# Pacing and placement of the routed-row sends on the Pool queue, from the steady batches to the end of the attention phase

A Trainium2 kernel in raw Bass, reviewed for correctness before it was run.

## The reference

~~~python
import numpy as np
import jax
import jax.numpy as jnp
def _softmax(x, axis=-1):
    return jax.nn.softmax(x, axis=axis)
def _gelu(x):
    return jax.nn.gelu(x, approximate=True)
def _silu(x):
    return jax.nn.silu(x)
def _sigmoid(x):
    return jax.nn.sigmoid(x)
def _layernorm(x, axis=-1, eps=1e-05):
    m = jnp.mean(x, axis=axis, keepdims=True)
    v = jnp.var(x, axis=axis, keepdims=True)
    return (x - m) / jnp.sqrt(v + eps)
def _scatter_add(tgt, idx, src, axis=0):
    return tgt.at[idx].add(src)
def _segment_sum(src, seg, n):
    return jax.ops.segment_sum(src, seg, n)
kernel_name = 'mk_adaln_d1_jaxref_r4_25defa'
def setup_inputs(seed: int=0):
    np.random.seed(seed)
    _w = jnp.asarray
    def _L0_attn_setup():
        import jax, jax.numpy as jnp
        import numpy as np
        B, S, D = (2, 512, 256)
        H = 16
        HD = D // H
        WINDOW = 128
        SCALE = HD ** (-0.5)
        def _local_mask(seq_len):
            idx = jnp.arange(seq_len)
            band = jnp.abs(idx[:, None] - idx[None, :]) <= WINDOW // 2
            return jnp.where(band, 0.0, -jnp.inf).astype(jnp.float32)
        key = jax.random.key(seed)
        ks = jax.random.split(key, 5)
        x = jax.random.normal(ks[0], (B, S, D), dtype=jnp.float32)
        w_qkv = jax.random.normal(ks[1], (D, 3 * D), dtype=jnp.float32) * D ** (-0.5)
        b_qkv = jax.random.normal(ks[2], (3 * D,), dtype=jnp.float32) * 0.02
        w_out = jax.random.normal(ks[3], (D, D), dtype=jnp.float32) * D ** (-0.5)
        b_out = jax.random.normal(ks[4], (D,), dtype=jnp.float32) * 0.02
        return {'x': x, 'w_qkv': w_qkv, 'b_qkv': b_qkv, 'w_out': w_out, 'b_out': b_out}
    _L0_attn_in = _L0_attn_setup()
    def _L0_ffn_setup():
        import jax, jax.numpy as jnp
        import numpy as np
        B, S, H, I = (2, 512, 256, 128)
        E, K, G, TG = (64, 8, 8, 4)
        SCALE = 2.5
        CAP = 256
        key = jax.random.key(seed)
        ks = jax.random.split(key, 6)
        hidden_states = jax.random.normal(ks[0], (B, S, H), jnp.float32)
        gate_w = jax.random.normal(ks[1], (E, H), jnp.float32) * 0.02
        gate_bias = jax.random.normal(ks[2], (E,), jnp.float32) * 0.02
        w_gate = jax.random.normal(ks[3], (E, H, I), jnp.float32) * (1.0 / np.sqrt(H))
        w_up = jax.random.normal(ks[4], (E, H, I), jnp.float32) * (1.0 / np.sqrt(H))
        w_down = jax.random.normal(ks[5], (E, I, H), jnp.float32) * (1.0 / np.sqrt(I))
        return {'hidden_states': hidden_states, 'gate_w': gate_w, 'gate_bias': gate_bias, 'w_gate': w_gate, 'w_up': w_up, 'w_down': w_down}
    _L0_ffn_in = _L0_ffn_setup()
    _L0_c = _w((lambda *s: np.random.randn(*s).astype(np.float32) * 0.05)(8, 256))
    _L0_wmod = _w((lambda *s: np.random.randn(*s).astype(np.float32) * 0.05)(256, 6 * 256) * 256 ** (-0.5))
    _d = {'L0_attn_x': _L0_attn_in['x'], 'L0_attn_w_qkv': _L0_attn_in['w_qkv'], 'L0_attn_b_qkv': _L0_attn_in['b_qkv'], 'L0_attn_w_out': _L0_attn_in['w_out'], 'L0_attn_b_out': _L0_attn_in['b_out'], 'L0_ffn_gate_w': _L0_ffn_in['gate_w'], 'L0_ffn_gate_bias': _L0_ffn_in['gate_bias'], 'L0_ffn_w_gate': _L0_ffn_in['w_gate'], 'L0_ffn_w_up': _L0_ffn_in['w_up'], 'L0_ffn_w_down': _L0_ffn_in['w_down'], 'L0_c': _L0_c, 'L0_wmod': _L0_wmod}
    _x0 = _d['L0_attn_x']
    _d['L0_attn_x'] = jax.random.normal(jax.random.fold_in(jax.random.key(seed), 1), (8, 512, 256), dtype=_x0.dtype)
    del _x0
    return _d
def reference(L0_attn_x, L0_attn_w_qkv, L0_attn_b_qkv, L0_attn_w_out, L0_attn_b_out, L0_ffn_gate_w, L0_ffn_gate_bias, L0_ffn_w_gate, L0_ffn_w_up, L0_ffn_w_down, L0_c, L0_wmod):
    def _L0_attn_ref(x, w_qkv, b_qkv, w_out, b_out):
        import jax, jax.numpy as jnp
        import numpy as np
        B, S, D = (2, 512, 256)
        H = 16
        HD = D // H
        WINDOW = 128
        SCALE = HD ** (-0.5)
        def _local_mask(seq_len):
            idx = jnp.arange(seq_len)
            band = jnp.abs(idx[:, None] - idx[None, :]) <= WINDOW // 2
            return jnp.where(band, 0.0, -jnp.inf).astype(jnp.float32)
        b, s, _ = x.shape
        qkv = x @ w_qkv + b_qkv
        qkv = qkv.reshape(b, s, 3, H, HD).transpose(2, 0, 3, 1, 4)
        q, k, v = (qkv[0], qkv[1], qkv[2])
        mask = _local_mask(s)
        scores = jnp.einsum('bhqd,bhkd->bhqk', q, k) * SCALE + mask
        attn = jax.nn.softmax(scores, axis=-1)
        out = jnp.einsum('bhqk,bhkd->bhqd', attn, v)
        out = out.transpose(0, 2, 1, 3).reshape(b, s, D)
        return out @ w_out + b_out
    def _L0_ffn_ref(hidden_states, gate_w, gate_bias, w_gate, w_up, w_down):
        import jax, jax.numpy as jnp
        import numpy as np
        B, S, H, I = (2, 512, 256, 128)
        E, K, G, TG = (64, 8, 8, 4)
        SCALE = 2.5
        CAP = 256
        b, s, h = hidden_states.shape
        x = hidden_states.reshape(-1, h)
        n = x.shape[0]
        logits = x.astype(jnp.float32) @ gate_w.astype(jnp.float32).T
        scores = jax.nn.sigmoid(logits)
        sfc = scores + gate_bias[None, :]
        group_scores = jax.lax.top_k(sfc.reshape(n, G, E // G), 2)[0].sum(-1)
        gidx = jax.lax.top_k(group_scores, TG)[1]
        gmask = jnp.zeros((n, G), bool).at[jnp.arange(n)[:, None], gidx].set(True)
        smask = jnp.repeat(gmask, E // G, axis=1)
        tmp = jnp.where(smask, sfc, -jnp.inf)
        topk_idx = jax.lax.top_k(tmp, K)[1]
        topk_w = jnp.take_along_axis(scores, topk_idx, axis=1)
        topk_w = topk_w / (topk_w.sum(-1, keepdims=True) + 1e-20)
        topk_w = topk_w * SCALE
        e = topk_idx.reshape(-1)
        token = jnp.repeat(jnp.arange(n), K)
        oh = jax.nn.one_hot(e, E, dtype=jnp.int32)
        pos = jnp.take_along_axis(jnp.cumsum(oh, 0) - 1, e[:, None], 1)[:, 0]
        valid = pos < CAP
        pos_c = jnp.where(valid, pos, CAP)
        buf = jnp.zeros((E, CAP + 1, h), x.dtype).at[e, pos_c].set(x[token])[:, :CAP]
        g = jnp.einsum('ech,ehi->eci', buf, w_gate)
        u = jnp.einsum('ech,ehi->eci', buf, w_up)
        y = jnp.einsum('eci,eih->ech', jax.nn.silu(g) * u, w_down)
        y_slots = y[e, jnp.minimum(pos, CAP - 1)]
        w_slot = topk_w.reshape(-1) * valid.astype(topk_w.dtype)
        out = jnp.zeros((n, h), jnp.float32).at[token].add(y_slots * w_slot[:, None])
        return out.reshape(b, s, h)
    x = L0_attn_x
    mod = (_silu(L0_c) @ L0_wmod).reshape(L0_c.shape[0], 6, 1, -1)
    sa, ca, ga, sb, cb, gb = (mod[:, 0], mod[:, 1], mod[:, 2], mod[:, 3], mod[:, 4], mod[:, 5])
    ga = (2 * (ga >= 0) - 1) * jnp.maximum(jnp.abs(ga), 0.25)
    gb = (2 * (gb >= 0) - 1) * jnp.maximum(jnp.abs(gb), 0.25)
    h = _layernorm(x, axis=-1) * (1 + ca) + sa
    x = x + ga * _L0_attn_ref(h, L0_attn_w_qkv, L0_attn_b_qkv, L0_attn_w_out, L0_attn_b_out)
    h = _layernorm(x, axis=-1) * (1 + cb) + sb
    x = x + gb * _L0_ffn_ref(h, L0_ffn_gate_w, L0_ffn_gate_bias, L0_ffn_w_gate, L0_ffn_w_up, L0_ffn_w_down)
    return x
_drawn_inputs = setup_inputs
def setup_inputs(seed=0):
    import zlib
    import numpy as np
    out = dict(_drawn_inputs(seed))
    spreads = {}
    factors = {'L0_attn_b_qkv': 4.962, 'L0_attn_b_out': 5.555}
    for name, (base, spread) in spreads.items():
        noise = np.random.default_rng([zlib.crc32(name.encode()), seed]).standard_normal(out[name].shape)
        drawn = base * np.exp(spread * noise) if base else spread * noise
        out[name] = jnp.asarray(drawn.astype(out[name].dtype))
    for name, factor in factors.items():
        out[name] = (out[name] * factor).astype(out[name].dtype)
    return out
~~~

## The kernel before

This version passed the check below.

Parts that the change does not touch are left out, as marked.

~~~python
from contextlib import ExitStack
import concourse.bass as bass
from concourse import mybir
F32 = mybir.dt.float32
BF16 = mybir.dt.bfloat16
F16 = mybir.dt.float16
I32 = mybir.dt.int32
I16 = mybir.dt.int16
U32 = mybir.dt.uint32
ALU = mybir.AluOpType
ACT = mybir.ActivationFunctionType
AX_X = mybir.AxisListType.X
P = 128
B, S, D = 8, 512, 256
H, HD, BAND = 16, 16, 64
E, K, G, TG = 64, 8, 8, 4
CAP, I = 256, 128
N = B * S
T = S // P
C = D // P
U = T + 1
KW = S + 2 * BAND
QUADS, HQ = H // 4, 4
SLOTS = QUADS * U
EG = E // G
SCALE = float(HD) ** -0.5
EPS = 1e-5
ROUTE_SCALE = 2.5
HW = D + E + 4
IDCOL = D + E
SLOTROWS = E * CAP
BEHIND = float(1 << 19)
NEG = -1e30
TAKEN = -3e38
PAIRS = [(0, 0), (0, 1), (1, 0), (1, 1), (0, 2), (2, 0)]
MROW = len(PAIRS) * HD
KROWS = MROW + 2
NPT = 4
TURN = (0, 2, 1, 3)
PER = dict(
    xn=T, mcol=1, stats=T, aggr=T, rstd=4, hTp=C, hT=C, proj=4, part=12, sub=8, vp=3, v=3, Sp=8 * QUADS, smax=2 * 8 * QUADS, m2=2 * QUADS, mTp=QUADS, mT=QUADS, STp=10 * QUADS,
    exp=10 * QUADS, pv=10 * QUADS, oTs=QUADS, oTp=QUADS, rec=QUADS, on=QUADS,
    onTp=C, onT=C, op=2, t1=2, x1=2, xs=1, stats2=T, aggr2=T + 2, rstd2=2, h2=2 * T, h2Tp=C, h2T=C,
    lg=1, ex=1, route=38, pre=T + 1, idc=1, cntp=1, key=2, near=T,
    qk_ld=192, qk_ld1=192, mrow_ld=64, c_ld=32, x1_st=16,
)
AT = dict(
# ... lines 48 to 59 left out
    zero=(3,),
)
BEHIND_IT = dict(
    onT=(2, 3),
    op=(4, 6),
    x1=(4, 6),
    x1_store=(14,),
    xs=(10,),
    stats2=(5, 6),
    c_rstd=(5, 6),
    norm2=(6, 8),
    h2T=(9, 10),
    lg=(11,),
    route=(11, 12, 13, 14, 14, 15, 16, 17, 17, 18, 19, 22),
    cnt=(20,),
    key=(21,),
)
LAST_BUT_ONE = dict(
    onT=(2, 3),
    op=(4, 5),
    x1=(4, 5),
    x1_store=(11,),
    xs=(10,),
    stats2=(4, 5),
    c_rstd=(5, 5),
    norm2=(6, 7),
    h2T=(8, 10),
    lg=(11,),
    route=(11, 12, 13, 13, 13, 14, 14, 15, 15, 16, 17, 18),
    cnt=(19,),
    key=(17,),
)
LAST_BUT_TWO = dict(
    onT=(2, 3),
    op=(4, 5),
    x1=(4, 5),
    x1_store=(10,),
    xs=(8,),
    stats2=(4, 6),
    c_rstd=(5, 6),
    norm2=(7, 8),
    h2T=(9, 9),
    lg=(10,),
    route=(10, 11, 11, 11, 12, 12, 13, 13, 13, 14, 15, 16),
    cnt=(16,),
    key=(17,),
)
SECOND = dict(
    load_x=(0,),
    stats=(0, 0),
    a_rstd=(3,),
    a_norm=(2,),
    a_mod=(2,),
    hT=(3, 4),
    proj=(5, 5, 8, 8),
    sub=(6, 6, 7, 7, 9, 9, 10, 10),
    part=(5, 5, 6, 6, 7, 7, 8, 8, 9, 9, 10, 10),
    store=(8, 8, 11, 11),
    stack=(9, 14),
    v=(13, 14, 15),
)
def in_turn(bt, n, per):
    if bt.b > 1:
        return divmod(n, per)
    half, r = divmod(n, 2 * per)
    k, j = divmod(r, 2)
    return 2 * half + j, k
def steps(name, now, slot):
    for b, table, where in ((now.b + 1, SECOND if now.b == 0 else AT, slot), (now.b + 2, AT, slot - SLOTS)):
        for k, s in enumerate(table[name] if b < B else ()):
            if s == where:
                yield batch(b), k
def at(name, slot):
    return [k for k, s in enumerate(AT[name]) if s == slot]
def behind(name, now, slot):
    for b, where in ((now.b - 2, slot + SLOTS), (now.b - 1, slot)):
        table = BEHIND_IT if b < B - 3 else LAST_BUT_TWO if b == B - 3 else LAST_BUT_ONE
        for k, s in enumerate(table[name] if b >= 0 else ()):
            if s == where:
                yield batch(b), k
TWO_SENDS = (3, 4, 5, 7, 9, 10, 12, 13, 14, 16, 18, 19)
FIRST_SEND = BEHIND_IT["key"][0] + 1
SENDS = {slot: 1 + (slot % SLOTS in TWO_SENDS) for slot in range(FIRST_SEND, FIRST_SEND + SLOTS)}
assert sum(SENDS.values()) == T * K
SENDS_OF = [SENDS] * B
SENDS_OF[B - 4] = {slot: 2 for slot in range(FIRST_SEND, FIRST_SEND + T * K // 2)}
LATE_SEND = LAST_BUT_TWO["key"][0] + 1
SENDS_OF[B - 3] = {slot: 2 for slot in range(LATE_SEND, LATE_SEND + T * K // 2)}
SENDS_OF[B - 2] = {slot: 2 for slot in range(max(LATE_SEND + T * K // 2 - SLOTS, LAST_BUT_ONE["key"][0] + 1), SLOTS)}
SENDS_OF[B - 1] = {}
def sends(now, slot):
    for b, where in ((now.b - 3, slot + 2 * SLOTS), (now.b - 2, slot + SLOTS), (now.b - 1, slot)):
        if b >= 0 and where in SENDS_OF[b]:
            first = sum(n for s, n in SENDS_OF[b].items() if s < where)
            yield batch(b), range(first, min(first + SENDS_OF[b][where], T * K))
HALVES = (slice(0, T // 2), slice(T // 2, T))
ROUTE_PARTS = [0, 3, 7, 11, 14, 17, 20, 23, 27, 31, 32, 36, 38]
class Batch:
    def __init__(self, b, half, par):
        self.b, self.half, self.par = b, half, par
def batch(b):
    return Batch(b, b // 2, b % 2)
def build(nc, x, w_qkv, b_qkv, w_out, b_out, gate_w, gate_bias, w_gate, w_up, w_down, c, wmod, out):
    with ExitStack() as ctx:
        sems = {name: ctx.enter_context(nc.semaphore("s_" + name)) for name in PER}
        def sem(name):
            return ctx.enter_context(nc.semaphore(name))
        def ps(name, n=512):
            return ctx.enter_context(nc.psum_tensor(name, [P, n], F32))
        def dram(name, shape, dt=F32):
            return nc.dram_tensor(name, shape, dt, kind="Internal").ap()
        def hold(eng, s, v):
            if not isinstance(v, int):
                eng.compute_val(v)
                eng.wait_ge(s_const, NCONST)
            eng.wait_ge(s, v)
        def need(eng, s, v):
            if not isinstance(v, int) or v > 0:
                eng.wait_ge(s, v)
        def after(eng, name, bt, k, apart=False):
            v = bt.b * PER[name] + k
            if isinstance(v, int) and v <= 0:
                return
            if apart or eng is nc.sync or eng is nc.gpsimd:
                hold(eng, sems[name], v)
            else:
                eng.wait_ge(sems[name], v)
        def parts_stored(eng, b, j):
            if b >= 0:
                eng.wait_ge(parts_st[j], 16 * (b + 1))
        def part_made(eng, bt, j, k):
            order = 6 * (j // 2) + 2 * k + j % 2 if bt.b <= 1 else 3 * j + k
            after(eng, "part", bt, order + 1)
        s_par = sem("params_loaded")
        s_cin = sem("c_loaded")
        s_wm1 = sem("wmod_of_first_norm_loaded")
        s_wm2 = sem("rest_of_wmod_loaded")
        s_wq = sem("projection_weights_loaded")
        s_const = sem("constants_made")
        s_pe0 = sem("start_products")
        s_v0 = sem("start_vector_steps")
        s_a0 = sem("start_scalar_steps")
        s_ones = sem("rows_of_ones_loaded")
        s_mod_st = sem("mod_rows_stored")
        s_zero = sem("accumulators_zeroed")
        parts_st = [sem(f"parts_stored{j}") for j in range(4)]
        x_ld = [sem("x_loaded_even"), sem("x_loaded_odd")]
        sent = [sem("rows_sent_even"), sem("rows_sent_odd")]
        s_blank = sem("blank_rows_made")
        s_blank_st = sem("blank_rows_stored")
        s_ix2 = sem("operand_constants")
        s_v1 = sem("gate_steps")
        s_fg = sem("gate_rows_loaded")
        s_bo = sem("out_bias_steps")
        def sbt(stack, name, shape, dt=F32):
            return stack.enter_context(nc.sbuf_tensor(name, shape, dt))
        ident = sbt(ctx, "ident", [P, P])
        ACCROWS = N + CAP
        ZCOLS = ACCROWS * D // B // P // 2
        bS = [ps("scores0"), ps("scores1")]
        bST = [ps("scoresT0"), ps("scoresT1")]
        bO = ps("outT")
        bT = ps("turns")
        bA = ps("stageA")
        bC = ps("stageC")
        parts_d = [dram(f"parts_d{i}", [2, 3, D, S], BF16) for i in range(2)]
        mod_d = dram("mod_d", [B, 5, D])
        slots_d = dram("slots_d", [SLOTROWS, HW])
        acc_d = [dram(f"acc_d{i}", [ACCROWS, D]) for i in range(3)]
        att = ExitStack()
        sb = lambda name, shape, dt=F32: sbt(att, name, shape, dt)
        zero = sb("zero", [P, ZCOLS])
        identb = sb("identb", [P, P], BF16)
        onesb = sb("onesb", [P, P], BF16)
        before = sb("before", [P, P], BF16)
        ones64 = sb("ones64", [P, P], BF16)
        enum = sb("enum", [1, T * E], BF16)
        mask = sb("mask", [P, 3, 2 * P], BF16)
        lowerg = sb("lowerg", [P, G, G])
        token = sb("token", [P, N // P], I32)
        half_c = sb("half_c", [P, T])
        wqkv = sb("wqkv", [P, C, 3 * D])
        wo = sb("wo", [P, C, D])
        bqk = sb("bqk", [P, 4])
        bvc = sb("bvc", [P, C])
        bo = sb("bo", [P, D])
        gwT = sb("gwT", [P, C, E])
        gb = sb("gbias", [P, E])
        silT = sb("silT", [P, C, B])
        modT = sb("modT", [P, B, 4])
        xt = sb("xt", [P, T, D])
        xn = sb("xn", [P, T, D])
        stats = sb("stats", [P, T, 6])
        mv = sb("mv", [P, T, 2])
        ve = sb("ve", [P, T])
        rs = sb("rs", [P, T])
        nmean = sb("nmean", [P, T])
        mcol = sb("mcol", [P, 4])
        hT = sb("hT", [P, C, KW])
        parts = sb("parts", [P, 4, 3, S], BF16)
        Qs, Ks, Va = [], [], []
        for i in range(2):
            Qs.append(sb(f"Qs{i}", [P, H, S], BF16))
            Ks.append(sb(f"Ks{i}", [P, H, KW], BF16))
            Va.append(sb(f"Va{i}", [P, U, H, 32]))
        junk = sb("junk", [P, 2, 2 * P], BF16)
        mrowmax = sb("mrowmax", [P, HQ, T])
        M2 = sb("M2", [P, P], BF16)
        MT = sb("MT", [32, P], BF16)
        PT = [sb(f"PT{i}", [P, 2, 2 * P]) for i in range(NPT)]
        OTs = sb("OTs", [P, S])
        rec = sb("rec", [P, T, HQ])
        on = sb("on", [P, T, D])
        onT = sb("onT", [P, C, S])
        xc = sb("xc", [P, T, D])
        mr = sb("mr", [P, 4, D])
        bo3 = sb("bo3", [P, 2, D], BF16)
        x1 = sb("x1", [P, T, D])
        stats2 = sb("stats2", [P, T, 6])
        mv2 = sb("mv2", [P, T, 2])
        ve2 = sb("ve2", [P, T])
        rs2 = sb("rs2", [P, T])
        H2 = [sb(f"H2_{i}", [P, T, HW]) for i in range(2)]
        dest = [sb(f"dest{i}", [P, T, K], U32) for i in range(2)]
        blank = sb("blank", [P, 2, 4, HW])
        key = sb("key", [P, T, E])
        near = sb("near", [P, T, K])
        h2T = onT
        ex = sb("ex", [P, T * E])
        sc = sb("sc", [P, T * E])
        sfc = sb("sfc", [P, T * G, EG])
        tmp = sb("tmp", [P, T * G, EG])
        rep = sb("rep", [P, T * G, EG])
        pairs = sb("pairs", [P, 6, T * G, 4])
        gs = sb("gs", [P, 4, T * G])
        cmp1 = sb("cmp1", [P, T, G, G])
        cmp2 = sb("cmp2", [P, T, G, G])
        top8 = sb("top8", [P, T, 8])
        selb = sb("selb", [P, T * E], BF16)
        wsum = sb("wsum", [P, 3, T])
        Spre = sb("Spre", [P, T + 1, E], BF16)
        minus = sb("minus", [P, 2, P], BF16)
        bvw = rep[:, :, :].rearrange("p g e -> p (g e)").rearrange("p (c n) -> p c n", c=C)
        wm = Qs[1][:, 0:2 * B - 4, :].rearrange("p h n -> p (h n)").bitcast(F32).rearrange("p (c n) -> p c n", c=C)
        gw = on[0:E, 0, :]
        cin = xc[0:B, 0, :]
        sil = x1[0:B, 0:3, :]
        gates = onT[0:B, :, :].rearrange("b i (k d) -> b i k d", k=2)
        att.close()
        moe = ExitStack()
        sb = lambda name, shape, dt=F32: sbt(moe, name, shape, dt)
        NW, NX, NY = 36, 12, 6
        WEIGHTS_BEHIND = 19
        sb("beyond_parameters", [P, 7656])
        wgu, wd = [], []
        for i in range(NW):
            wgu.append(sb(f"wgu{i}", [P, 2, C, I]))
            wd.append(sb(f"wd{i}", [P, D]))
        xg = [sb(f"xg{i}", [P, 2, HW]) for i in range(NX)]
        xgT = [sb(f"xgT{i}", [P, C, CAP]) for i in range(2)]
        sg = [sb(f"sg{i}", [P, CAP]) for i in range(2)]
        hm = [sb(f"hm{i}", [P, CAP]) for i in range(2)]
# ... lines 322 to 327 left out
        NF = 8
# ... lines 329 to 343 left out
        ACC = [e % 3 if e < 54 else e % 2 for e in range(E)]
        NCONST = 29
        NSET = 4
        BLANKS = 32
        BLANK_AT = {0: [0, 0, 1, 1, 2, 2, 3, 4, 5, 14, 15, 16, 17, 18], 1: [0, 1, 2, 3, 4, 5, 6, 7, 8, 13, 14, 15]}
        BLANKS_FIRST = BLANKS - sum(len(v) for v in BLANK_AT.values())
        FILLS = {3: [0, 1], 4: [2, 3], 0: [4, 5], 1: [6, 7], 2: []}
        LATE = dict(onT=(bA, bST[0]), op=(bST[1], bO), h2T=(bA, bST[0]), lg=(bC, bS[0]), cnt=(bT, bS[1]))
        LATE_ROUTE = PER["route"] - 2 * (T // 2)
# ... lines 353 to 356 left out
        FIRST = (bS[0], bS[1], bST[0], bST[1])
# ... lines 358 to 379 left out
        def _(sp):
# ... lines 381 to 443 left out
            def body(prev, now, nxt):
                for slot in range(SLOTS):
                    g, u = divmod(slot, U)
                    for bt, _ in steps("load_x", now, slot):
# ... lines 448 to 492 left out
            def load_f2():
                rows_added(sp, max(e for e in range(E) if ACC[e] == 2))
                for b in range(B):
                    sp.dma_start(f2[b][:], acc_d[2][b * S:(b + 1) * S, :].rearrange("(p t) d -> p t d", p=P)
# ... lines 497 to 508 left out
                load_slots(e)
            for e in range(E):
                if NX <= e + 8 < E:
                    load_slots(e + 8)
                if e + NW < E:
                    sp.wait_ge(mo["yp"], e + 1)
                    load_w(slice(e + NW, e + NW + 1), e)
                if e == E - 5:
                    load_f2()
            sp.dma_start(fg[:], mod_d[:, 4, :].unsqueeze(0).to_broadcast([P, B, D])).then_inc(s_fg, 16)
            for e in range(E - NY, E):
                rows_added(sp, e)
            def load_f(i, n):
                for k in range(2):
                    sp.dma_start(fa[n][:, k], acc_d[k][0:N, :].rearrange("(b p t) d -> b p t d", b=B, p=P)[i]
                                 .rearrange("o p t d -> p (o t) d")).then_inc(mo["f_ld"][n], 16)
            def store_f(i, n):
                sp.dma_start(out[i].rearrange("o (p t) d -> p (o t) d", p=P), fa[n][:, 0]).then_inc(mo["f_st"], 16)
            for b in range(B):
                if b >= NF:
                    sp.wait_ge(mo["f_st"], 16 * (b - NF + 1))
                load_f(slice(b, b + 1), b % NF)
                if b >= NF - 1:
                    sp.wait_ge(mo["fsum"], 3 * (b - NF + 2))
                    store_f(slice(b - NF + 1, b - NF + 2), (b + 1) % NF)
            for b in range(B - NF + 1, B):
                sp.wait_ge(mo["fsum"], 3 * (b + 1))
                store_f(slice(b, b + 1), b % NF)
            sp.wait_ge(mo["f_st"], 16 * B)
        @block.gpsimd
        def _(pool):
            gp = nc.gpsimd
            n = [0]
            last_slot = pool.to_reg(SLOTROWS - 1)
            last_acc = pool.to_reg(ACCROWS - 1)
            def const(ins):
                ins.then_inc(s_const, 1)
                n[0] += 1
                pool.wait_ge(s_const, n[0])
            const(gp.memset(half_c[:], -0.5))
            const(gp.memset(ident[:], 0.0))
            const(gp.affine_select(out=ident[:], in_=ident[:], compare_op=ALU.not_equal, fill=1.0, base=0,
                                   pattern=[[-1, P]], channel_multiplier=1))
            const(gp.tensor_copy(identb[:], ident[:]))
            const(gp.tensor_scalar(minus[:, 0, :], ident[:], -1.0 / SCALE, None, ALU.mult))
            const(gp.tensor_scalar(minus[:, 1, :], ident[:], -1.0, None, ALU.mult))
            pool.wait_ge(s_blank, 1)
            gp.iota(blank[:, :, :, IDCOL].bitcast(I32), pattern=[[P, 2], [0, 4]], base=N, channel_multiplier=1).then_inc(s_blank, 1)
            def a_rstd(bt):
                after(pool, "aggr", bt, T)
                after(pool, "xn", bt, 0)
                gp.tensor_scalar(ve[:], mv[:, :, 1], EPS, None, ALU.add).then_inc(sems["rstd"], 1)
                after(pool, "rstd", bt, 1)
                gp.tensor_tensor(rs[:], ve[:], half_c[:], ALU.pow).then_inc(sems["rstd"], 1)
                gp.tensor_scalar(nmean[:], mv[:, :, 0], -1.0, None, ALU.mult).then_inc(sems["rstd"], 1)
                after(pool, "rstd", bt, 3)
                gp.tensor_tensor(nmean[:], nmean[:], rs[:], ALU.mult).then_inc(sems["rstd"], 1)
            def c_rstd(bt, half):
                ts = HALVES[half]
                after(pool, "aggr2", bt, 3 * half + 3)
                after(pool, "h2", bt, 0)
                gp.tensor_tensor(rs2[:, ts], ve2[:, ts], half_c[:, ts], ALU.pow).then_inc(sems["rstd2"], 1)
            def send(bt, i):
                if bt.b == B - 1 and i % (T // 2 * K) == 0:
                    half = i // (T // 2 * K)
                    after(pool, "key", bt, 2 * half + 2)
                    after(pool, "idc", bt, half + 1)
                    after(pool, "route", bt, LATE_ROUTE * (half + 1))
                    after(pool, "h2", bt, 4 * half + 4)
                elif i == 0:
                    pool.wait_ge(s_blank_st, 16 * BLANKS)
                    after(pool, "key", bt, 2)
                    after(pool, "idc", bt, 1)
                    after(pool, "route", bt, PER["route"])
                    after(pool, "h2", bt, 2 * T)
                t, k = divmod(i, K)
                pool.indirect_dma_start(
                    out=slots_d[:, :], in_=H2[bt.par][:, t, :], in_offset=None,
                    out_offset=bass.IndirectOffsetOnAxis(ap=dest[bt.par][:, t, k:k + 1], axis=0),
                    bounds_check=last_slot, oob_is_err=False).then_inc(sent[bt.par], 16)
            def send_some(bt, rows, now, slot):
                for n, i in enumerate(rows):
                    if n == 0:
                        after(pool, "exp", now, 2 * slot)
                    else:
                        after(pool, "pv", now, 2 * slot)
                    send(bt, i)
            def body(prev, now, nxt):
                for slot in range(SLOTS):
                    g, u = divmod(slot, U)
                    for bt, _ in steps("a_rstd", now, slot):
                        a_rstd(bt)
                    for bt, half in behind("c_rstd", now, slot):
                        c_rstd(bt, half)
                    for bt, rows in sends(now, slot):
                        send_some(bt, rows, now, slot)
            a_rstd(batch(0))
            const(gp.memset(onesb[:], 1.0))
            const(gp.memset(ones64[:], float(E)))
            const(gp.affine_select(out=before[:], in_=ones64[:], compare_op=ALU.is_gt, fill=0.0, base=0,
                                   pattern=[[1, P]], channel_multiplier=-1))
            const(gp.memset(mask[:], 0.0))
            const(gp.affine_select(out=mask[:], in_=mask[:], compare_op=ALU.is_ge, fill=NEG, base=0,
                                   pattern=[[0, 3], [1, 2 * P]], channel_multiplier=-1))
            const(gp.affine_select(out=mask[:], in_=mask[:], compare_op=ALU.is_ge, fill=NEG, base=2 * BAND,
                                   pattern=[[0, 3], [-1, 2 * P]], channel_multiplier=1))
            const(gp.memset(mask[:, 0, 0:BAND], NEG))
            const(gp.memset(mask[:, 2, 2 * P - BAND:2 * P], NEG))
            const(gp.iota(enum[:], pattern=[[0, T], [1, E]], base=0, channel_multiplier=0,
                          allow_small_or_imprecise_dtypes=True))
            const(gp.memset(lowerg[:], 1.0))
            const(gp.affine_select(out=lowerg[:], in_=lowerg[:], compare_op=ALU.is_gt, fill=0.0, base=0,
                                   pattern=[[1, G], [-1, G]], channel_multiplier=0))
            const(gp.iota(token[:], pattern=[[P, N // P]], base=0, channel_multiplier=1))
            const(gp.memset(zero[:], 0.0))
            for i in range(2):
                const(gp.memset(Va[i][:, :, :, HD:HD + 1], 1.0))
                const(gp.memset(Va[i][:, :, :, HD + 1:], 0.0))
            const(gp.memset(hT[:, :, 0:BAND], 0.0))
            const(gp.memset(hT[:, :, BAND + S:KW], 0.0))
            const(gp.memset(M2[:], 0.0))
            const(gp.memset(Spre[:], 0.0))
            for i in range(2):
                const(gp.memset(H2[i][:, :, IDCOL + 1:HW], 0.0))
            assert n[0] == NCONST
            batches(body)
            last = batch(B - 1)
            pre = batch(B - 2)
            for bt, _ in ((batch(b), 0) for b in range(B - 3, B - 2)):
                for i in range(sum(n for s, n in SENDS_OF[bt.b].items() if s < 2 * SLOTS), T * K):
                    send(bt, i)
            sent_before = sum(SENDS_OF[B - 2].values())
            for i in range(sent_before, sent_before + 8):
                send(pre, i)
            c_rstd(last, 0)
            for i in range(sent_before + 8, sent_before + 10):
                send(pre, i)
            c_rstd(last, 1)
            for i in range(sent_before + 10, T * K):
                send(pre, i)
            for i in range(T * K):
                send(last, i)
            def scatter(e):
                for h in range(2):
                    pool.indirect_dma_start(
                        out=acc_d[ACC[e]][:, :], in_=ys[e % NY][:, h, :], in_offset=None,
                        out_offset=bass.IndirectOffsetOnAxis(ap=xg[e % NX][:, h, IDCOL:IDCOL + 1].bitcast(U32), axis=0),
                        bounds_check=last_acc, oob_is_err=True, compute_op=ALU.add).then_inc(mo["y_st"][e % NY], 16)
            after(pool, "x1_st", Batch(B, 0, 0), 0)
            pool.wait_ge(s_zero, 16 * (4 * B + 1))
            for e in range(E):
                pool.wait_ge(mo["yc"], 2 * e + 2)
                same = [f for f in range(e) if ACC[f] == ACC[e]]
                if same:
                    rows_added(pool, same[-1])
                scatter(e)
        @block.scalar
        def _(act):
            sc_ = nc.scalar
            act.wait_ge(s_cin, 16)
            sc_.activation(sil[:, 0, :], cin, ACT.Exp, scale=-1.0).then_inc(s_a0, 1)
            def a_norm(bt):
                after(act, "rstd", bt, 4)
                after(act, "hTp", bt, 0)
                for t in range(T):
                    sc_.activation(xn[:, t, :], xt[:, t, :], ACT.Identity, scale=rs[:, t:t + 1], bias=nmean[:, t:t + 1]
                                   ).then_inc(sems["xn"], 1)
            def a_hT(bt, k, bank=bA):
# ... lines 677 to 731 left out
            def body(prev, now, nxt):
                for slot in range(SLOTS):
                    g, u = divmod(slot, U)
                    for i, s in enumerate(BLANK_AT.get(now.b, [])):
                        if s == slot:
                            store_blank(BLANKS_FIRST + sum(len(v) for b, v in BLANK_AT.items() if b < now.b) + i)
                    exps(now, g, u, 0)
                    exps(now, g, u, 1)
# ... lines 740 to 817 left out
        def _(pe):
# ... lines 819 to 905 left out
            def qrange(u):
                return max(u - 1, 0) * P, min(u + 1, T) * P
            def scoresT(bt, g, u, p):
                if u == 0 and p == 0:
# ... lines 910 to 949 left out
            def c_onT(bt, k, bank=bC):
                after(pe, "on", bt, QUADS)
                if bank is bC and k == 0:
                    after(pe, "key", bt, -1)
                elif bank is bC:
                    after(pe, "onT", bt, k)
# ... lines 956 to 995 left out
            def body(prev, now, nxt):
                for slot in range(SLOTS):
                    g, u = divmod(slot, U)
                    ahead = ahead_of(now, nxt, g, u)
# ... lines 1000 to 1086 left out
            def late_lg(h):
                after(pe, "h2T", last, h + 1)
                if h == 0:
                    after(pe, "key", last, -1)
                for i in range(2):
                    t = 2 * h + i
# ... lines 1093 to 1112 left out
            def turn_x(e):
                par = e % 2
                pe.wait_ge(mo["x_ld"][e % NX], 16 * (e // NX + 1))
                if e == 1:
                    after(pe, "key", batch(B - 1), 4)
                need(pe, mo["xTc"], e - 1)
                need(pe, mo["xTd"], e - 1)
# ... lines 1120 to 1152 left out
        def _(dve):
# ... lines 1154 to 1169 left out
            def maxima(bt, g, ks):
                for n in ks:
# ... lines 1172 to 1176 left out
                    for i in range(2):
# ... lines 1178 to 1180 left out
                        ins = v.tensor_tensor_reduce(out=junk[:, i, :], in0=bS[n % 2][:, i * 2 * P:(i + 1) * 2 * P],
                                                     in1=mask[:, edge, :], scale=1.0, scalar=TAKEN, op0=ALU.add,
                                                     op1=ALU.max, accum_out=mrowmax[:, h, t:t + 1])
                        ins.then_inc(sems["smax"], 1)
            def split_m(bt, g):
# ... lines 1186 to 1263 left out
            def late_route(bt, h):
# ... lines 1265 to 1269 left out
                def step(op, *args, **kw):
                    after(dve, "route", bt, done[0], apart=op in (v.max, v.match_replace))
                    op(*args, **kw).then_inc(sems["route"], 1)
                    done[0] += 1
# ... lines 1274 to 1285 left out
                step(v.tensor_tensor, f.rearrange("p (t g) e -> p t (g e)", t=n), per_t(s),
                     gb[:, :].unsqueeze(1).to_broadcast([P, n, E]), ALU.add)
                step(v.tensor_tensor, hi4, f[:, :, 0:4], f[:, :, 4:8], ALU.max)
                step(v.tensor_tensor, lo4, f[:, :, 0:4], f[:, :, 4:8], ALU.min)
                step(v.tensor_tensor, hi2[:, :, 0:2], hi4[:, :, 0:2], hi4[:, :, 2:4], ALU.max)
                step(v.tensor_tensor, q2[:, :, 0:2], hi4[:, :, 0:2], hi4[:, :, 2:4], ALU.min)
                step(v.tensor_tensor, r2[:, :, 0:2], lo4[:, :, 0:2], lo4[:, :, 2:4], ALU.max)
                step(v.tensor_tensor, lo2[:, :, 0:2], q2[:, :, 0:2], r2[:, :, 0:2], ALU.max)
                step(v.tensor_tensor, g0, hi2[:, :, 0], hi2[:, :, 1], ALU.max)
                step(v.tensor_tensor, g1, hi2[:, :, 0], hi2[:, :, 1], ALU.min)
                step(v.tensor_tensor, g2, lo2[:, :, 0], lo2[:, :, 1], ALU.max)
                step(v.tensor_tensor, g1, g1, g2, ALU.max)
                step(v.tensor_tensor, g3, g0, g1, ALU.add)
                step(v.tensor_tensor, more, other, own, ALU.is_gt)
# ... lines 1300 to 1307 left out
                for t in range(T)[ts]:
                    tt = tmp[:, t * G:(t + 1) * G, :].rearrange("p g e -> p (g e)")
                    rr = rep[:, t * G:(t + 1) * G, :].rearrange("p g e -> p (g e)")
                    step(v.max, top8[:, t, :], tt)
                    step(v.match_replace, rr, top8[:, t, :], tt, TAKEN)
                after(dve, "cntp", bt, 0)
# ... lines 1314 to 1330 left out
            def late_key(bt, h):
                ts = HALVES[h]
                after(dve, "cntp", bt, h + 1)
                if h == 0:
                    need(dve, sent[bt.par], 16 * T * K * (bt.b // 2))
                v.scalar_tensor_tensor(key[:, ts, :].rearrange("p t e -> p (t e)"), selb[:, 2 * h * E:2 * (h + 1) * E], BEHIND,
                                       LATE["cnt"][h][:, 0:2 * E], ALU.mult, ALU.subtract).then_inc(sems["key"], 1)
                after(dve, "key", bt, 2 * h + 1)
                for t in range(T)[ts]:
                    v.max(near[:, t, :], key[:, t, :]).then_inc(sems["near"], 1)
                after(dve, "near", bt, 2 * h + 2)
                v.tensor_scalar(dest[bt.par][:, ts], near[:, ts], -1.0, BEHIND, ALU.mult, ALU.add).then_inc(sems["key"], 1)
            def c_route(bt, part):
                done = [ROUTE_PARTS[part]]
                def step(op, *args, **kw):
                    after(dve, "route", bt, done[0], apart=op in (v.max, v.match_replace))
                    op(*args, **kw).then_inc(sems["route"], 1)
                    done[0] += 1
# ... lines 1349 to 1354 left out
                def pick(t):
                    tt = tmp[:, t * G:(t + 1) * G, :].rearrange("p g e -> p (g e)")
                    rr = rep[:, t * G:(t + 1) * G, :].rearrange("p g e -> p (g e)")
                    step(v.max, top8[:, t, :], tt)
                    step(v.match_replace, rr, top8[:, t, :], tt, TAKEN)
                if part == 0:
# ... lines 1361 to 1365 left out
                elif part == 1:
                    step(v.tensor_tensor, hi4, sfc[:, :, 0:4], sfc[:, :, 4:8], ALU.max)
                    step(v.tensor_tensor, lo4, sfc[:, :, 0:4], sfc[:, :, 4:8], ALU.min)
                    step(v.tensor_tensor, hi2[:, :, 0:2], hi4[:, :, 0:2], hi4[:, :, 2:4], ALU.max)
                    step(v.tensor_tensor, q2[:, :, 0:2], hi4[:, :, 0:2], hi4[:, :, 2:4], ALU.min)
                elif part == 2:
                    step(v.tensor_tensor, r2[:, :, 0:2], lo4[:, :, 0:2], lo4[:, :, 2:4], ALU.max)
                    step(v.tensor_tensor, lo2[:, :, 0:2], q2[:, :, 0:2], r2[:, :, 0:2], ALU.max)
                    step(v.tensor_tensor, gs[:, 0, :], hi2[:, :, 0], hi2[:, :, 1], ALU.max)
                    step(v.tensor_tensor, gs[:, 1, :], hi2[:, :, 0], hi2[:, :, 1], ALU.min)
                elif part == 3:
                    step(v.tensor_tensor, gs[:, 2, :], lo2[:, :, 0], lo2[:, :, 1], ALU.max)
                    step(v.tensor_tensor, gs[:, 1, :], gs[:, 1, :], gs[:, 2, :], ALU.max)
                    step(v.tensor_tensor, gs[:, 3, :], gs[:, 0, :], gs[:, 1, :], ALU.add)
                elif part == 4:
# ... lines 1381 to 1419 left out
            def e_key(bt):
                after(dve, "cntp", bt, 1)
                need(dve, sent[bt.par], 16 * T * K * (bt.b // 2))
                v.scalar_tensor_tensor(key[:, :, :].rearrange("p t e -> p (t e)"), selb[:], BEHIND, bC[:, 0:T * E],
                                       ALU.mult, ALU.subtract).then_inc(sems["key"], 1)
                after(dve, "key", bt, 1)
                for t in range(T):
                    v.max(near[:, t, :], key[:, t, :]).then_inc(sems["near"], 1)
                after(dve, "near", bt, T)
                v.tensor_scalar(dest[bt.par][:], near[:], -1.0, BEHIND, ALU.mult, ALU.add).then_inc(sems["key"], 1)
            gg = gates[:, 0].rearrange("b k d -> b (k d)")
            sgn = sil[:, 0:2, :].rearrange("b k d -> b (k d)")
            def mod_gates(part):
# ... lines 1433 to 1437 left out
                elif part == 1:
                    dve.wait_ge(s_v1, 3)
                    v.tensor_scalar(sgn, gg, 0.0, 2.0, ALU.is_ge, ALU.mult).then_inc(s_v1, 1)
                    dve.wait_ge(s_v1, 4)
                    v.scalar_tensor_tensor(gg, gg, -1.0, gg, ALU.mult, ALU.max).then_inc(s_v1, 1)
                    v.tensor_scalar(sgn, sgn, 1.0, None, ALU.subtract).then_inc(s_v1, 1)
                else:
                    dve.wait_ge(s_v1, 6)
                    v.tensor_scalar(gg, gg, 0.25, None, ALU.max).then_inc(s_v1, 1)
                    dve.wait_ge(s_v1, 7)
                    v.tensor_tensor(gg, gg, sgn, ALU.mult).then_inc(s_v0, 1)
                    dve.wait_ge(s_v0, 9)
                    v.reciprocal(sil[:, 2, :], gates[:, 0, 1, :]).then_inc(s_v0, 1)
            def body(prev, now, nxt):
                for slot in range(SLOTS):
                    g, u = divmod(slot, U)
                    ahead = ahead_of(now, nxt, g, u)
# ... lines 1455 to 1464 left out
                    for bt, part in behind("route", now, slot):
                        c_route(bt, part)
                    for bt, _ in behind("key", now, slot):
                        e_key(bt)
                    for bt, half in steps("stats", now, slot):
# ... lines 1470 to 1553 left out
_INS = ["L0_attn_x", "L0_attn_w_qkv", "L0_attn_b_qkv", "L0_attn_w_out", "L0_attn_b_out", "L0_ffn_gate_w",
        "L0_ffn_gate_bias", "L0_ffn_w_gate", "L0_ffn_w_up", "L0_ffn_w_down", "L0_c", "L0_wmod"]
def kernel(**inputs):
# ... lines 1557 to 1561 left out
    for name in _INS:
        a = np.ascontiguousarray(inputs[name])
        arrays[name + "_dram"] = a
        args.append(nc.dram_tensor(name + "_dram", a.shape, mybir.dt.from_np(a.dtype), kind="ExternalInput").ap())
    out = nc.dram_tensor("out_dram", (B, S, D), F32, kind="ExternalOutput").ap()
# ... lines 1567 to 1570 left out
~~~

## The change

The change spreads the 32 indirect row sends of each batch differently over the attention slots, so that they fall where the Pool queue and the DMA engines disturb the other work least. Batches 4, 5 and 6 lose their special compressed schedules: batch 4 uses the normal one, batch 5 the normal one up to the end of the loops, and batch 6 sends everything after the loops. After each send inside the loops, Pool clears a small scratch tile, `pause`, so that consecutive sends do not arrive in a burst. A semaphore, `s_pause`, keeps each clear behind the previous one.

~~~diff
--- before.py
+++ after.py
@@ -136,17 +136,15 @@
         table = BEHIND_IT if b < B - 3 else LAST_BUT_TWO if b == B - 3 else LAST_BUT_ONE
         for k, s in enumerate(table[name] if b >= 0 else ()):
             if s == where:
                 yield batch(b), k
-TWO_SENDS = (3, 4, 5, 7, 9, 10, 12, 13, 14, 16, 18, 19)
+TWO_SENDS = (1, 2, 4, 6, 7, 11, 12, 14, 15, 16, 17, 18)
 FIRST_SEND = BEHIND_IT["key"][0] + 1
 SENDS = {slot: 1 + (slot % SLOTS in TWO_SENDS) for slot in range(FIRST_SEND, FIRST_SEND + SLOTS)}
 assert sum(SENDS.values()) == T * K
 SENDS_OF = [SENDS] * B
-SENDS_OF[B - 4] = {slot: 2 for slot in range(FIRST_SEND, FIRST_SEND + T * K // 2)}
-LATE_SEND = LAST_BUT_TWO["key"][0] + 1
-SENDS_OF[B - 3] = {slot: 2 for slot in range(LATE_SEND, LATE_SEND + T * K // 2)}
-SENDS_OF[B - 2] = {slot: 2 for slot in range(max(LATE_SEND + T * K // 2 - SLOTS, LAST_BUT_ONE["key"][0] + 1), SLOTS)}
+SENDS_OF[B - 3] = {slot: n for slot, n in SENDS.items() if slot < 2 * SLOTS}
+SENDS_OF[B - 2] = {}
 SENDS_OF[B - 1] = {}
 def sends(now, slot):
     for b, where in ((now.b - 3, slot + 2 * SLOTS), (now.b - 2, slot + SLOTS), (now.b - 1, slot)):
         if b >= 0 and where in SENDS_OF[b]:
@@ -204,8 +202,9 @@
         s_zero = sem("accumulators_zeroed")
         parts_st = [sem(f"parts_stored{j}") for j in range(4)]
         x_ld = [sem("x_loaded_even"), sem("x_loaded_odd")]
         sent = [sem("rows_sent_even"), sem("rows_sent_odd")]
+        s_pause = sem("pauses_made")
         s_blank = sem("blank_rows_made")
         s_blank_st = sem("blank_rows_stored")
         s_ix2 = sem("operand_constants")
         s_v1 = sem("gate_steps")
@@ -237,8 +236,9 @@
         mask = sb("mask", [P, 3, 2 * P], BF16)
         lowerg = sb("lowerg", [P, G, G])
         token = sb("token", [P, N // P], I32)
         half_c = sb("half_c", [P, T])
+        pause = sb("pause", [P, 384])
         wqkv = sb("wqkv", [P, C, 3 * D])
         wo = sb("wo", [P, C, D])
         bqk = sb("bqk", [P, 4])
         bvc = sb("bvc", [P, C])
@@ -585,15 +585,20 @@
                 pool.indirect_dma_start(
                     out=slots_d[:, :], in_=H2[bt.par][:, t, :], in_offset=None,
                     out_offset=bass.IndirectOffsetOnAxis(ap=dest[bt.par][:, t, k:k + 1], axis=0),
                     bounds_check=last_slot, oob_is_err=False).then_inc(sent[bt.par], 16)
+            paused = [0]
             def send_some(bt, rows, now, slot):
                 for n, i in enumerate(rows):
                     if n == 0:
                         after(pool, "exp", now, 2 * slot)
                     else:
                         after(pool, "pv", now, 2 * slot)
                     send(bt, i)
+                    if paused[0] > 0:
+                        pool.wait_ge(s_pause, paused[0])
+                    gp.memset(pause[:], 0.0).then_inc(s_pause, 1)
+                    paused[0] += 1
             def body(prev, now, nxt):
                 for slot in range(SLOTS):
                     g, u = divmod(slot, U)
                     for bt, _ in steps("a_rstd", now, slot):
~~~

## The check

The check is the build for the chip, then a run in the instruction-level simulator with its race detector on. The run must end, and the outputs must be finite and agree with the reference within bounds. The ways it can end:

A. it passes
B. a data race: two accesses to the same memory (SBUF, PSUM or DRAM) that nothing orders, a PSUM bank conflict among them
C. a semaphore race: a wait that different increments can meet, or an increment or clear that is not ordered with a wait and can change what the wait sees
D. deadlock or hang: instructions wait on each other for ever, whether the build finds the cycle, the simulator stops, or the run times out
E. NaN or inf turns up in an output or on the way
F. wrong values: finite, but they differ from the reference by more than the check allows
G. a read of memory that was never written or still holds another tile's data, or an access out of bounds
H. the build refuses the kernel: no space, an operand or instruction that the hardware rules do not allow, or a check of the builder such as low-precision accumulation
I. the chip stops the program with an error

## The review, before the run

**Send counts.** `FIRST_SEND` is 22, so `SENDS` covers slots 22 to 41. Twelve residues in `TWO_SENDS` give 8 + 24 = 32, and the assert holds.
- Batch 4 sends at `where` 22..39 in loop 6 and 40..41 in slots 0 and 1 of loop 7. All 32 go out.
- Batch 5 keeps 22..39, which is 18 slots with 11 doubled, so 29 sends. The tail loop starts from the same sum (29) and issues 29..31.
- Batch 6 has an empty table, so `sent_before` is 0. The tail issues 0..7, 8..9 and 10..31. Index 0 is among them, so its guards (`key`, `idc`, `route`, `h2`) are executed.
- Batch 7 is unchanged.

**H2 and dest reuse.** Both are indexed by parity and read by DMAs still in flight.
- `e_key` of batch 6 waits `sent[0]` for 16·32·3 = 1536, which is batches 0, 2 and 4. Batch 4 ends in slot 1 of loop 7; batch 6 writes H2 in slots 6 and 7 and its key in slot 17.
- `late_key` of batch 7 waits `sent[1]` for 1536, and the last 48 of those now come from the tail.
- The H2 write of batch 7 is in hidden lines. The earlier version needed the same guard, so a 1536 wait must already exist. Later issue does not weaken it.

**Deadlock.** The three leftover sends of batch 5 have `i != 0` and wait for nothing. The first send of batch 6 waits for DVE work of loop 7, which does not need `c_rstd(last, …)`. Eleven sends now precede `c_rstd(last, 0)`. That costs time but closes no cycle. In the loops, `after(pool, "exp", now, 2 * slot)` and the `pv` twin refer only to earlier slots.

**s_pause.** Only Pool increments it and only Pool waits. Before memset n+1 it waits for n, so the write-after-write on `pause` is ordered. The schedule uses Python integers (`SENDS_OF[b]` is indexed with them), so `paused` counts truly: 160 + 29 = 189. The 189th increment is never awaited, but later Pool instructions such as `c_rstd(last, …)` carry semaphores.

**Space.** `pause` is 384·4 = 1536 bytes per partition. Adding up `att` with 64-byte rounding gives about 204.7 KB, plus 0.5 KB for `ident`. With `pause` that is about 206.8 KB (decimal). The Trainium skill's SBUF page gives about 208 KiB (212,992 bytes) usable, so it fits.

**Overlay of the expert phase: least trust.** `att` and `moe` share addresses, and `beyond_parameters` stays 7656 words = 30,624 bytes. Every tensor after `half_c` rises by 1536 bytes.
- Before, byte 30,624 fell about 1.15 KB into `parts`. Now it falls in the last several hundred bytes of `hT`, so `wgu0` covers the tail of `hT[:, 1, …]`.
- `hT` is last read by the v products of batch 7. The v products of batch 7 are placed in loop 6 (`steps` yields `now.b + 1` there).
- Nineteen weights end at 88,992, which is under `Qs[1]` now. Weights loaded early overwrite the batch 6 operands, so their wait should be on the end of batch 6's products. The PE issues those around or after the v products, and the skill's TensorE page says matmuls complete in program order.
- The hidden `load_w` condition is not visible. If the first weights wait only for `parts` to be stored, `hT` would race.
- At the upper end the shift puts weights over earlier, already dead tensors. `xg` is loaded after the sends, and the tensors under it are nearly the same as before.
- The final tiles (`f2`, `fa`, `fg`) may lie over `pause`. Their loads follow Pool's later scatters, which relies on Pool's in-order completion being accepted.

**Other.** `pause` is never read, so there is no uninitialised read. Values, layouts and destinations are untouched, so numerics are the same. `LATE_SEND` has no remaining use in the visible lines. One more semaphore should fit.

Chances: A 0.74, B 0.11, C 0.02, D 0.04, E 0.01, F 0.02, G 0.02, H 0.03, I 0.01.

Forecast: A

## The result

The version passed the check.

## An earlier try

An earlier version of this change failed with a data race:

~~~text
RaceCondition: Single-core race (core 0)
WRITE(pause) without proper synchronization with prior op WRITE(pause) which is Pool instruction #55, but this WRITE is only synchronized with Pool instructions through #53.
Prior Instruction I-1021 :  PL Memset out=[dt.float32@pause_set:[[384, 128], [1, 384]]] mode=Const constant=0 
Current Instruction I-1024 :  PL Memset out=[dt.float32@pause_set:[[384, 128], [1, 384]]] mode=Const constant=0 
~~~

From that version to this one:

~~~diff
--- before.py
+++ after.py
@@ -197,18 +197,19 @@
         s_pe0 = sem("start_products")
         s_v0 = sem("start_vector_steps")
         s_a0 = sem("start_scalar_steps")
         s_ones = sem("rows_of_ones_loaded")
         s_mod_st = sem("mod_rows_stored")
         s_zero = sem("accumulators_zeroed")
         parts_st = [sem(f"parts_stored{j}") for j in range(4)]
         x_ld = [sem("x_loaded_even"), sem("x_loaded_odd")]
         sent = [sem("rows_sent_even"), sem("rows_sent_odd")]
+        s_pause = sem("pauses_made")
         s_blank = sem("blank_rows_made")
         s_blank_st = sem("blank_rows_stored")
         s_ix2 = sem("operand_constants")
         s_v1 = sem("gate_steps")
         s_fg = sem("gate_rows_loaded")
         s_bo = sem("out_bias_steps")
         def sbt(stack, name, shape, dt=F32):
             return stack.enter_context(nc.sbuf_tensor(name, shape, dt))
         ident = sbt(ctx, "ident", [P, P])
@@ -579,26 +580,30 @@
                     after(pool, "key", bt, 2)
                     after(pool, "idc", bt, 1)
                     after(pool, "route", bt, PER["route"])
                     after(pool, "h2", bt, 2 * T)
                 t, k = divmod(i, K)
                 pool.indirect_dma_start(
                     out=slots_d[:, :], in_=H2[bt.par][:, t, :], in_offset=None,
                     out_offset=bass.IndirectOffsetOnAxis(ap=dest[bt.par][:, t, k:k + 1], axis=0),
                     bounds_check=last_slot, oob_is_err=False).then_inc(sent[bt.par], 16)
+            paused = [0]
             def send_some(bt, rows, now, slot):
                 for n, i in enumerate(rows):
                     if n == 0:
                         after(pool, "exp", now, 2 * slot)
                     else:
                         after(pool, "pv", now, 2 * slot)
                     send(bt, i)
-                    gp.memset(pause[:], 0.0)
+                    if paused[0] > 0:
+                        pool.wait_ge(s_pause, paused[0])
+                    gp.memset(pause[:], 0.0).then_inc(s_pause, 1)
+                    paused[0] += 1
             def body(prev, now, nxt):
                 for slot in range(SLOTS):
                     g, u = divmod(slot, U)
                     for bt, _ in steps("a_rstd", now, slot):
                         a_rstd(bt)
                     for bt, half in behind("c_rstd", now, slot):
                         c_rstd(bt, half)
                     for bt, rows in sends(now, slot):
                         send_some(bt, rows, now, slot)
~~~

## Which parts matter

Each of these was run through the same check:

- the change without its part at lines 140 to 140 (from `TWO_SENDS = (3, 4, 5, 7, 9, 10, 12, 13, 14, 16, 18, 19)`) of the kernel before: passed the check
- the change without its part at lines 596 to 596 (from `def body(prev, now, nxt):`) of the kernel before: passed the check

## Why

**The pause tile.** Each send in the loops is followed by `gp.memset(pause[:], 0.0).then_inc(s_pause, 1)`, so Pool writes the same bytes again and again. The earlier try had only `gp.memset(pause[:], 0.0)`. The detector refused it: the second WRITE was "only synchronized with Pool instructions through #53" while the first was #55. Pool's program order was not accepted as an ordering between the two writes.

The passing version adds `pool.wait_ge(s_pause, paused[0])` in front of every memset but the first. With n memsets issued, `paused[0]` is n, and the wait asks for exactly n increments. No other engine touches `s_pause` in the lines shown, and memset n+1 is not issued before that wait, so no other increment can satisfy it. The wait cannot hang, because what it waits for is an earlier memset on Pool that depends on nothing later.

The run with the new lines in front of `def body(prev, now, nxt):` left out also passed. The memsets are therefore not needed to pass the check.

**No row is skipped or sent twice.**
- `SENDS` runs over 22 to 41 and sums to 32, as the assert demands.
- Batch 4 issues 22 to 39 in loop 6, and 40 and 41 in slots 0 and 1 of loop 7.
- Batch 5 keeps `slot < 2 * SLOTS`: 18 slots, 11 of them doubled, so 29 sends. The tail starts its range at the same sum and issues 29, 30 and 31.
- Batch 6 has `SENDS_OF[B - 2] = {}`, so `sent_before` is 0 and the tail issues 0 to 31.

The old tables gave 32 for batch 5 inside the loops and 4 for batch 6. A tail with those numbers written in would have lost rows. It recomputes both sums instead.

The run with the old `TWO_SENDS` and the rest of the change also passed. There batch 5 sends 30 rows in loop 7 and two in the tail, so the tail follows the table.

**Guards of the first send.** The branch `elif i == 0:` holds the waits on `key`, `idc`, `route` and `h2`. For batch 6, index 0 moved into the tail and is still issued, so those waits still run there before any of its rows.

**Reuse of `dest` and `H2`.** `need(dve, sent[bt.par], 16 * T * K * (bt.b // 2))` asks for 1536 for batch 6. That is batches 0, 2 and 4. Batch 4's last sends stand in slots 0 and 1 of loop 7, and batch 6's key step stands in slot 17. For batch 7, `late_key` asks for 1536 on the odd semaphore. The last three of those sends stand in the tail before `c_rstd(last, 0)` and carry no wait of their own.

A schedule that put those three sends behind a step needing batch 7's key would have closed a cycle (not run). The wait that protects the write of `H2` is in lines left out.

**Moved addresses.** `pause` moves everything allocated after it in `att` up by 1536 bytes, while `beyond_parameters` keeps its size. The expert tiles therefore cover other old tensors than before. The passing runs raised no race there and gave right values, but the waits in front of the early weight loads are left out. No run isolates this shift: in both partial runs shown, the `pause` tile stayed.

## On a chip

The pass does not show whether the memsets really space the sends out on a chip, where, as the Trainium skill's "DMA: Bandwidth & Descriptors" page says, Pool's own Q7 cores write the descriptors of these DMAs. Whether the earlier try's unguarded memsets would have done harm on silicon is also open: the skill's "GPSIMD Engine Reference" names the danger for a read of partitions that a different core wrote, and nothing shown measures two writes by the same core. Both write the same zeros and no line shown reads `pause`, so their order among themselves changes no byte; what could matter is a late clear against a later tile at the same addresses.

## The review in hindsight

The forecast was right. The step that decided it was "Before memset n+1 it waits for n, so the write-after-write on `pause` is ordered." The earlier try confirms that this is the hinge, since the same memsets without that wait were refused.

The send counts (32, 29 plus 3, 0 plus 32) also hold, and the run with the old `TWO_SENDS` passing fits the claim that the tail reads its start from the table.

One step rested on an assumption, which the review named. For the final tiles the review leaned on "Pool's in-order completion being accepted". The earlier try shows that program order alone is not accepted between two Pool writes. What can cover the 189th memset here is a wait on the semaphore of a later Pool compute instruction, such as those of `c_rstd(last, …)`. The message's wording, "synchronized with Pool instructions through #53", suggests that such a wait covers the instructions before it, but no run here isolates that.

The overlay of the expert phase was named as least trusted and did not fail. Its waits are in lines left out.

## What to carry to other kernels

When a filler or scratch write is repeated on one engine other than TensorE, order it behind the previous write, for example with a semaphore and a wait as here: the race detector here did not accept Pool's program order for two memsets of one tile. When a schedule table changes, recount every item through the loops and the tail, and check that the tail's starting index comes from the table and that guards tied to the first item still run. A new tile can also move the tiles allocated after it in the same stack, as it did here, so tensors that share addresses with a later phase need a second look.
